# A change to a kernel

A Trainium2 kernel in Tile for eight cores. Each change is traced through the code before it is run; then its result is given, and at the end why.

## The inputs

The reference program's inputs, by name, type and shape, before any split over the cores:

~~~text
L0_attn_x: bfloat16 [8, 512, 128]
L0_ffn_gate_weight: bfloat16 [64, 128]
L0_ffn_e_bias: bfloat16 [64]
L0_ffn_w1: bfloat16 [64, 64, 128]
L0_ffn_w2: bfloat16 [64, 128, 64]
L0_ffn_w3: bfloat16 [64, 64, 128]
L0_ffn_shared_gate: bfloat16 [128, 128]
L0_ffn_shared_up: bfloat16 [128, 128]
L0_ffn_shared_down: bfloat16 [128, 128]
~~~

## The kernel

This version passes the check below.

~~~python
import ml_dtypes
import numpy as np
import concourse.bass as bass
from concourse import mybir
BF = mybir.dt.bfloat16
FP16 = mybir.dt.float16
F32 = mybir.dt.float32
ACT = mybir.ActivationFunctionType
ALU = mybir.AluOpType
AX = mybir.AxisListType
GROUPS = [list(range(8))]
def input_shard_spec():
    a = ("core_a", "core_b", "hbm")
    return {
        "L0_attn_x": (a, None, None),
        "L0_ffn_w1": (a, None, None),
        "L0_ffn_w2": (a, None, None),
        "L0_ffn_w3": (a, None, None),
    }
def kernel(tc, ins, outs):
    nc = tc.nc
    x, gate, ebias = ins["L0_attn_x"], ins["L0_ffn_gate_weight"], ins["L0_ffn_e_bias"]
    w1, w2, w3 = ins["L0_ffn_w1"], ins["L0_ffn_w2"], ins["L0_ffn_w3"]
    sg, su, sd = ins["L0_ffn_shared_gate"], ins["L0_ffn_shared_up"], ins["L0_ffn_shared_down"]
    out = outs[0]
    bf = ml_dtypes.bfloat16
    ident = np.eye(128, dtype=np.float32)
    c = np.arange(896)[None, :]
    ustep = (c - 384 >= np.arange(128)[:, None]).astype(np.float32)
    cb_np = ustep.astype(bf)
    p = np.arange(128)
    tiny = np.broadcast_to(-(np.arange(64) + 1) * 1e-20, (128, 64)).astype(np.float32)
    hmask = (p[:, None] // 8 == np.arange(16)[None, :]).astype(np.float32)
    ca_np = np.concatenate([ident.astype(bf), hmask.view(bf), hmask.astype(bf)], axis=1)
    cf_np = np.concatenate([tiny, ident], axis=1).astype(np.float32)
    lt_np = -(np.arange(9)[None, :] < np.arange(8)[:, None]).astype(np.float32)
    lt_np[:, 8] = 128.5
    ca_d = nc.inline_tensor(ca_np, name="ca_tab")
    cb_d = nc.inline_tensor(cb_np, name="cb_tab")
    cf_d = nc.inline_tensor(cf_np, name="cf_tab")
    lt_d = nc.inline_tensor(lt_np, name="lt_tab")
    wk_d = nc.dram_tensor("wk_dram", [64, 512], BF)
    xh_d = nc.dram_tensor("xh_dram", [16, 512, 8], BF)
    from contextlib import ExitStack
    BANK = 2048
    with ExitStack() as es:
        cp = es.enter_context(tc.sbuf_pool(name="const", bufs=1))
        wp = es.enter_context(tc.sbuf_pool(name="work", bufs=2))
        fb = es.enter_context(tc.sbuf_pool(name="fb", bufs=1))
        pp = es.enter_context(tc.psum_pool(name="pp", bufs=1))
        def ptile(shape, dt, tag, bank, bufs=1):
            return pp.tile(shape, dt, name=tag, tag=tag, offset=bank * BANK, bufs=bufs)
        def rt(shape, dt=F32):
            return ptile(shape, dt, "rt", 7)
        nmh = cp.tile([128, 1], F32, name="nmh")
        nc.gpsimd.memset(nmh[:], -0.5)
        euler = cp.tile([128, 1], F32, name="euler")
        nc.gpsimd.memset(euler[:], float(np.e))
        zero = cp.tile([128, 512], BF, name="zero")
        nc.vector.memset(zero[:], 0.0)
        def warm(n, width=512):
            pz = ptile([128, 512], F32, "po", 6)
            for _ in range(n):
                nc.tensor.matmul(pz[:, 0:width], zero[:, 0:128], zero[:, 0:width], start=True, stop=True)
        ones = cp.tile([128, 1], BF, name="ones")
        nc.gpsimd.memset(ones[:], 1.0)
        mean_w = cp.tile([128, 1], BF, name="mean_w")
        nc.gpsimd.memset(mean_w[:], 1.0 / 512)
        xm = cp.tile([128, 4, 16, 128], BF, name="xm")
        nc.vector.memset(xm[:, 0, 8:16], 0.0)
        nc.vector.memset(xm[:, 1], 0.0)
        nc.gpsimd.memset(xm[:, 2:4], 0.0)
        warm(5)
        ca = cp.tile([128, 176], BF, name="ca")
        nc.scalar.dma_start(out=ca[:], in_=ca_d[:, :])
        x_sb = cp.tile([128, 4, 128], BF, name="x_sb")
        nc.sync.dma_start(out=x_sb[:], in_=x[0].rearrange("(k p) d -> p k d", p=128))
        cf = cp.tile([128, 192], F32, name="cf")
        nc.sync.dma_start(out=cf[:], in_=cf_d[:, :])
        idb = ca[:, 0:128]
        hmb = ca[:, 160:176]
        hm = ca[:, 128:160].bitcast(F32)
        tiny_t, idf = cf[:, 0:64], cf[:, 64:192]
        graw = cp.tile([64, 128], BF, name="graw")
        nc.sync.dma_start(out=graw[:], in_=gate[:, :])
        w13raw = cp.tile([128, 2, 4, 128], BF, name="w13raw")
        w2raw = cp.tile([128, 8, 64], BF, name="w2raw")
        nc.sync.dma_start(out=w13raw[:, 0], in_=w1.rearrange("e f h -> (e f) h").rearrange("(q p) h -> p q h", p=128))
        nc.sync.dma_start(out=w13raw[:, 1], in_=w3.rearrange("e f h -> (e f) h").rearrange("(q p) h -> p q h", p=128))
        nc.sync.dma_start(out=w2raw[:], in_=w2.rearrange("e h f -> h e f"))
        eb_b = cp.tile([128, 64], BF, name="eb_b")
        nc.sync.dma_start(out=eb_b[:], in_=ebias[:].unsqueeze(0).broadcast_to([128, 64]))
        sraw = cp.tile([128, 3, 128], BF, name="sraw")
        nc.sync.dma_start(out=sraw[:, 0], in_=sg[:, :])
        nc.sync.dma_start(out=sraw[:, 1], in_=su[:, :])
        nc.sync.dma_start(out=sraw[:, 2], in_=sd[:, :])
        cb = cp.tile([128, 896], BF, name="cb")
        nc.sync.dma_start(out=cb[:], in_=cb_d[:, 0:896])
        ust = cb[:, 0:896]
        pid = nc.sync.partition_id()
        lt = cp.tile([64, 9], F32, name="lt")
        nc.sync.dma_start(out=lt[:], in_=lt_d[bass.ds(pid, 1), :].broadcast_to([64, 9]))
        xT = cp.tile([128, 512], BF, name="xT")
        pts2 = [ptile([128, 256], BF, "tt", 4, 2) for _ in range(2)]
        for k in range(4):
            nc.tensor.transpose(pts2[k // 2][:, (k % 2) * 128 : (k % 2 + 1) * 128], x_sb[:, k], idb)
        pmu = rt([128, 1])
        for k in range(4):
            nc.tensor.matmul(pmu[:], x_sb[:, k], mean_w[:], start=(k == 0), stop=(k == 3))
        nc.vector.tensor_copy(xT[:, 0:256], pts2[0][:])
        nc.scalar.copy(xT[:, 256:512], pts2[1][:])
        wbc = cp.tile([128, 32, 512], BF, name="wbc")
        xsq = wbc[:, 31]
        nc.scalar.activation(xsq, xT[:], ACT.Square)
        def mask(eng, s, h):
            eng.tensor_scalar(xm[:, s, h], xT[:, s * 128 : (s + 1) * 128], hm[:, h : h + 1], None, ALU.mult)
        for h in list(range(8, 16)) + list(range(8)):
            s0 = 0 if h >= 8 else 1
            nc.sync.dma_start(
                out=xm[8 * h : 8 * h + 8, s0:4, h],
                in_=xT[8 * h : 8 * h + 8, s0 * 128 : 512].rearrange("p (s t) -> p s t", t=128),
            )
        for h in range(2):
            mask(nc.vector, 0, h)
        warm(2)
        musum = cp.tile([128, 1], F32, name="musum")
        muf = cp.tile([128, 16], F32, name="muf")
        mub = cp.tile([128, 2, 16], BF, name="mub")
        nc.vector.tensor_copy(musum[:], pmu[:])
        nc.vector.tensor_scalar(muf[:], hm, musum[:], None, ALU.mult)
        nc.vector.tensor_copy(mub[:, 0], muf[:])
        nc.vector.tensor_tensor(mub[:, 1], muf[:], mub[:, 0], ALU.subtract)
        mu2 = cp.tile([128, 16], BF, name="mu2")
        nc.gpsimd.tensor_tensor(mu2[:], mub[:, 0], mub[:, 0], ALU.mult)
        for h in range(2, 8):
            mask(nc.vector, 0, h)
        scr = wbc[:, 24:30].bitcast(F32).rearrange("p (c a) b -> p c (a b)", a=2)
        sco, prd, slow = scr[:, 0], scr[:, 1], scr[:, 2].rearrange("p (s d) -> p s d", s=4)
        bad = cp.tile([128, 64], BF, name="bad")
        badr = cp.tile([128, 1], BF, name="badr")
        c156 = cp.tile([128, 128], BF, name="c156")
        nc.gpsimd.memset(c156[:], 156.0)
        flag = cp.tile([128, 1], mybir.dt.int32, name="flag")
        nc.gpsimd.memset(slow, 0.0)
        mone = cp.tile([128, 1], F32, name="mone")
        nc.gpsimd.memset(mone[:], -1.0)
        def range_check(pnrm):
            for k in range(4):
                nc.tensor.matmul(pnrm[:, k], xsq[:, k * 128 : (k + 1) * 128], hmb, start=True, stop=False)
                nc.tensor.matmul(pnrm[:, k], c156[:], mu2[:], start=False, stop=True)
            nc.vector.tensor_scalar(bad[:], pnrm.rearrange("p k h -> p (k h)"), 75.0, 0.0, ALU.is_gt, ALU.add, accum_out=badr[:])
        def range_flag():
            pf = rt([128, 1])
            nc.tensor.matmul(pf[:], c156[:], badr[:], start=True, stop=True)
            nc.vector.tensor_copy(flag[:], pf[:])
        def slow_attention():
            rv = nc.gpsimd.value_load(flag[0:1, 0:1], min_val=0, max_val=156 * 128 * 64)
            with tc.If(rv > 0):
                g = nc.gpsimd
                kb = wbc[:, 0:8].rearrange("p a (b d) -> p (a b) d", d=8)
                kc = wbc[:, 8:24].bitcast(F32).rearrange("p (d a) b -> p d (a b)", a=2)
                def tree(v, n, op):
                    while n > 1:
                        n //= 2
                        if op == ALU.add:
                            g.tensor_tensor(v[..., 0:n], v[..., 0:n], v[..., n : 2 * n], ALU.add)
                        else:
                            g.tensor_tensor(v[..., 0:n], v[..., 0:n], v[..., n : 2 * n], ALU.subtract)
                            g.tensor_scalar(v[..., 0:n], v[..., 0:n], 0.0, None, ALU.max)
                            g.tensor_tensor(v[..., 0:n], v[..., 0:n], v[..., n : 2 * n], ALU.add)
                g.dma_start(out=xh_d.rearrange("h (k p) d -> p k h d", p=128)[:, 0], in_=x_sb[:, 0].rearrange("p (h d) -> p h d", d=8))
                for k in range(1, 4):
                    g.dma_start(out=xh_d.rearrange("h (k p) d -> p k h d", p=128)[:, k], in_=x_sb[:, k].rearrange("p (h d) -> p h d", d=8))
                for h in range(16):
                    g.dma_start(out=kb, in_=xh_d[h : h + 1].broadcast_to([128, 512, 8]))
                    km = fb.tile([128, 8], F32, name="km")
                    g.tensor_copy(kc, kb.rearrange("p k d -> p d k"))
                    tree(kc, 512, ALU.add)
                    g.tensor_scalar(km[:], kc[:, :, 0], 1.0 / 512, None, ALU.mult)
                    g.tensor_tensor(kc, kb.rearrange("p k d -> p d k"), km[:].unsqueeze(2).broadcast_to([128, 8, 512]), ALU.subtract)
                    q = fb.tile([128, 8], F32, name="q")
                    o8 = fb.tile([128, 8], F32, name="o8")
                    for s in range(4):
                        g.tensor_tensor(q[:], x_sb[:, s, h * 8 : h * 8 + 8], km[:], ALU.subtract)
                        g.tensor_scalar(sco, kc[:, 0], q[:, 0:1], None, ALU.mult)
                        for d in range(1, 8):
                            g.tensor_scalar(prd, kc[:, d], q[:, d : d + 1], None, ALU.mult)
                            g.tensor_tensor(sco, sco, prd, ALU.add)
                        g.tensor_copy(prd, sco)
                        tree(prd, 512, ALU.max)
                        g.tensor_scalar(sco, sco, prd[:, 0:1], -87.0, ALU.subtract, ALU.max)
                        g.tensor_tensor(sco, euler[:].broadcast_to([128, 512]), sco, ALU.pow)
                        for d in range(8):
                            g.tensor_tensor(prd, sco, kb[:, :, d], ALU.mult)
                            tree(prd, 512, ALU.add)
                            g.tensor_copy(o8[:, d : d + 1], prd[:, 0:1])
                        tree(sco, 512, ALU.add)
                        g.tensor_tensor(sco[:, 0:1], sco[:, 0:1], mone[:], ALU.pow)
                        g.tensor_scalar(slow[:, s, h * 8 : h * 8 + 8], o8[:], sco[:, 0:1], None, ALU.mult)
        V = cp.tile([128, 64, 9], FP16, name="V")
        ck = cp.tile([128, 64], F32, name="ck")
        PE = {mybir.EngineType.PE}
        def prep_values():
            pk2 = rt([128, 2, 4, 16])
            pkey = pk2[:, 0]
            for k in range(4):
                for c in range(2):
                    nc.tensor.matmul(pkey[:, k], xT[:, k * 128 : (k + 1) * 128], mub[:, c], start=(c == 0), stop=(c == 1))
            nc.scalar.activation(ck[:], pkey.rearrange("p k h -> p (k h)"), ACT.Exp, scale=-1.0)
            nc.vector.tensor_copy(V[:, :, 8], ck[:])
            nc.vector.tensor_tensor(
                V[:, :, 0:8],
                x_sb[:].rearrange("p k (h d) -> p (k h) d", d=8),
                ck[:].unsqueeze(2).broadcast_to([128, 64, 8]),
                ALU.mult,
            )
            range_check(pk2[:, 1])
        wmine = cp.tile([128, 3, 512], BF, name="wmine")
        wall = cp.tile([128, 8, 3, 512], BF, name="wall")
        sT = cp.tile([128, 3, 128], BF, name="sT")
        gT = cp.tile([128, 64], F32, name="gT")
        ebp = cp.tile([128, 64], F32, name="ebp")
        def prep_weights():
            for m in range(3):
                ptw = rt([128, 512], BF)
                for q in range(4):
                    src = w13raw[:, m, q] if m < 2 else w2raw[:].rearrange("p e f -> p (e f)")[:, q * 128 : (q + 1) * 128]
                    nc.tensor.transpose(ptw[:, q * 128 : (q + 1) * 128], src, idb)
                    if q == 1:
                        yield
                nc.vector.tensor_copy(wmine[:, m], ptw[:])
                yield
            pts = rt([128, 512], BF)
            for m in range(3):
                nc.tensor.transpose(pts[:, m * 128 : (m + 1) * 128], sraw[:, m], idb)
            nc.tensor.transpose(pts[:, 384:448], graw[:], idb[0:64, 0:64])
            yield
            nc.vector.tensor_copy(sT[:], pts[:, 0:384].rearrange("p (a b) -> p a b", a=3))
            nc.vector.tensor_copy(gT[:], pts[:, 384:448])
            nc.vector.tensor_scalar(ebp[:], eb_b[:], 0.5, None, ALU.add)
            yield
            with tc.collective(replica_groups=GROUPS, shared_outs=[wall[:]], sems=1) as cc:
                (recv,) = cc.sems
                cc.remote_dma_broadcast_einops(
                    wall[:].rearrange("p r m f -> p r (m f)"),
                    wmine[:].rearrange("p m f -> p (m f)"),
                    remote_sem=recv,
                    repeat="R p f -> S p R f",
                )
                yield
                cc.wait_inc(recv, 16, acquire=[wall[:]])
            yield
        x1 = cp.tile([128, 4, 128], F32, name="x1")
        x1T = cp.tile([128, 512], BF, name="x1T")
        Msel = cp.tile([128, 4, 64], BF, name="Msel")
        wTs = cp.tile([64, 512], F32, name="wTs")
        estash = cp.tile([128, 6, 16, 128], BF, name="estash")
        stash_ix = {(1, 0): 0, (2, 0): 1, (3, 0): 2, (2, 1): 3, (3, 1): 4, (3, 2): 5}
        def ln_stats(src):
            st = wp.tile([128, 6], F32, name="st")
            nc.vector.bn_stats(st[:], src)
            mv = wp.tile([128, 2], F32, name="mv", bufs=3)
            nc.vector.bn_aggr(mv[:], st[:])
            ve = wp.tile([128, 1], F32, name="ve")
            rs = wp.tile([128, 1], F32, name="rs", bufs=3)
            nc.gpsimd.tensor_scalar(ve[:], mv[:, 1:2], 1.0, 1e-5, ALU.mult, ALU.add)
            nc.gpsimd.tensor_tensor(rs[:], ve[:], nmh[:], ALU.pow)
            return mv, rs
        def layernorm(dst, src):
            mv, rs = ln_stats(src)
            nc.vector.tensor_scalar(dst, src, mv[:, 0:1], rs[:], ALU.subtract, ALU.mult)
        units = [(s_, h0, nh) for s_, nh in ((0, 2), (1, 2), (2, 4), (3, 8)) for h0 in range(0, 16, nh)]
        def scores(s, h0, nh):
            nk = 4 - s
            w = nh * 128
            ps = ptile([128, 1024], F32, "S", 0, 2)
            for jj in range(nk):
                for c in range(0, w, 512):
                    c1 = min(w, c + 512)
                    nc.tensor.matmul(
                        ps[:, jj * w + c : jj * w + c1],
                        xT[:, (s + jj) * 128 : (s + jj + 1) * 128],
                        xm[:, s, h0 : h0 + nh].rearrange("p h t -> p (h t)")[:, c:c1],
                        start=True,
                        stop=True,
                    )
            es_t = wp.tile([128, 1024], BF, name="es_t", bufs=5)
            nc.scalar.activation(es_t[:, 0 : nk * w], ps[:, 0 : nk * w], ACT.Exp)
            return es_t
        def keep_transposed(s, h0, nh, es_t):
            nk = 4 - s
            if nk == 1:
                return
            ptt = ptile([128, nk - 1, nh, 128], BF, "tt", 4, 2)
            for jj in range(1, nk):
                for i in range(nh):
                    nc.tensor.transpose(ptt[:, jj - 1, i], es_t[:, (jj * nh + i) * 128 : (jj * nh + i + 1) * 128], idb)
            i0 = stash_ix[(s + 1, s)]
            nc.vector.tensor_copy(estash[:, i0 : i0 + nk - 1, h0 : h0 + nh], ptt[:])
        def pv(s, h0, nh, es_t, po):
            for i in range(nh):
                h = h0 + i
                for j in range(4):
                    lhs = (
                        es_t[:, ((j - s) * nh + i) * 128 : ((j - s) * nh + i + 1) * 128]
                        if j >= s
                        else estash[:, stash_ix[(s, j)], h]
                    )
                    nc.tensor.matmul(po[:, h], lhs, V[:, j * 16 + h], start=(j == 0), stop=(j == 3))
        def route(s, po):
            rc = wp.tile([128, 16], F32, name="rc")
            nc.vector.reciprocal(rc[:], po[:, :, 8])
            att = wp.tile([128, 128], F32, name="att")
            nc.vector.tensor_tensor(
                att[:].rearrange("p (h d) -> p h d", d=8),
                po[:, :, 0:8],
                rc[:].unsqueeze(2).broadcast_to([128, 16, 8]),
                ALU.mult,
            )
            nc.vector.copy_predicated(att[:], flag[:].broadcast_to([128, 128]), slow[:, s])
            yield 0
            ys = wp.tile([128, 128], F32, name="ys", bufs=3)
            nc.vector.tensor_tensor(ys[:], att[:], x_sb[:, s], ALU.add)
            mv, rs = ln_stats(ys[:])
            yield 1
            nc.vector.tensor_scalar(x1[:, s], ys[:], mv[:, 0:1], rs[:], ALU.subtract, ALU.mult)
            yield 2
            p1 = ptile([128, 128], F32, "po", 6) if s == 3 else rt([128, 128])
            nc.tensor.transpose(p1[:], x1[:, s], idf)
            yield 3
            x1Tf = wp.tile([128, 128], F32, name="x1Tf")
            if s >= 2:
                nc.scalar.copy(x1Tf[:], p1[:])
                nc.scalar.copy(x1T[:, s * 128 : (s + 1) * 128], p1[:])
            else:
                nc.vector.tensor_copy(x1Tf[:], p1[:])
                nc.gpsimd.tensor_copy(x1T[:, s * 128 : (s + 1) * 128], x1Tf[:])
            yield 4
            pl = rt([128, 64])
            nc.tensor.matmul(pl[:], x1Tf[:], gT[:], start=True, stop=True)
            th = wp.tile([128, 64], F32, name="th", bufs=3)
            nc.scalar.activation(th[:], pl[:], ACT.Tanh, scale=0.5)
            sc = wp.tile([128, 64], F32, name="sc", bufs=3)
            nc.gpsimd.tensor_scalar(sc[:], th[:], 0.5, 0.5, ALU.mult, ALU.add)
            yield 5
            sfc = wp.tile([128, 64], F32, name="sfc")
            nc.vector.scalar_tensor_tensor(sfc[:], th[:], 0.5, ebp[:], ALU.mult, ALU.add)
            m8 = wp.tile([128, 8, 8], F32, name="m8")
            for gidx in range(8):
                nc.vector.max(m8[:, gidx], sfc[:, gidx * 8 : (gidx + 1) * 8])
            gs = wp.tile([128, 8], F32, name="gs")
            nc.vector.tensor_tensor(gs[:], m8[:, :, 0], m8[:, :, 1], ALU.add)
            gm = wp.tile([128, 8], F32, name="gm")
            nc.vector.max(gm[:], gs[:])
            yield 6
            tmp = wp.tile([128, 64], F32, name="tmp", bufs=3)
            nc.vector.scalar_tensor_tensor(
                tmp[:].rearrange("p (a b) -> p a b", b=8),
                gs[:].unsqueeze(2).broadcast_to([128, 8, 8]),
                gm[:, 3:4],
                sfc[:].rearrange("p (a b) -> p a b", b=8),
                ALU.is_ge,
                ALU.mult,
            )
            nc.vector.tensor_tensor(tmp[:], tmp[:], tiny_t, ALU.add)
            t8 = wp.tile([128, 8], F32, name="t8", bufs=3)
            nc.vector.max(t8[:], tmp[:])
            nc.vector.tensor_scalar(Msel[:, s], tmp[:], t8[:, 7:8], None, ALU.is_ge)
            yield 7
            wu = wp.tile([128, 64], F32, name="wu", bufs=3)
            den = wp.tile([128, 1], F32, name="den")
            nc.vector.scalar_tensor_tensor(wu[:], tmp[:], t8[:, 7:8], sc[:], ALU.is_ge, ALU.mult, accum_out=den[:])
            nc.vector.tensor_scalar(den[:], den[:], 1e-20, 0.4, ALU.add, ALU.mult)
            nc.vector.reciprocal(den[:], den[:])
            (nc.gpsimd if s == 0 else nc.vector).tensor_scalar(wu[:], wu[:], den[:], None, ALU.mult)
            yield 8
            pw = rt([64, 128])
            nc.tensor.transpose(pw[:], wu[:], idf)
            yield 9
            nc.scalar.copy(wTs[:, s * 128 : (s + 1) * 128], pw[:])
            yield 10
        prs = cp.tile([128, 17, 2, 512], BF, name="prs")
        def wtile(j, m):
            return sT[:, m] if j == 32 else wall[:, j // 4, m, (j % 4) * 128 : (j % 4 + 1) * 128]
        ffn_units = [(q, t) for t in range(2) for q in range(17)]
        gu = {}
        def ffn_mm(k, fill=0):
            q, t = ffn_units[k]
            tok = slice(256 * t, 256 * t + 256)
            n = 2 if q < 16 else 1
            pair = []
            for m in range(2):
                pm = ptile([128, 2, 256], F32, "G", 4, 2) if m == 0 else ptile([128, 2, 256], F32, "U", 0, 4)
                for _ in range(fill):
                    nc.tensor.matmul(pm[:].rearrange("p a b -> p (a b)"), zero[:, 0:128], zero[:], start=True, stop=True)
                for i in range(n):
                    nc.tensor.matmul(pm[:, i], wtile(2 * q + i, m), x1T[:, tok], start=True, stop=True)
                pair.append(pm)
            gu[k] = pair
        def ffn_act(k, pool):
            q, t = ffn_units[k]
            tok = slice(256 * t, 256 * t + 256)
            n = 2 if q < 16 else 1
            pg, pu = gu.pop(k)
            sl = wp.tile([128, 2, 256], BF, name="sl", bufs=4)
            nc.scalar.activation(sl[:, 0:n], pg[:, 0:n], ACT.Silu)
            if pool:
                ub = wp.tile([128, 2, 256], BF, name="ub", bufs=3)
                nc.scalar.copy(ub[:, 0:n], pu[:, 0:n])
                nc.gpsimd.tensor_tensor(prs[:, q, 0:n, tok], ub[:, 0:n], sl[:, 0:n], ALU.mult)
            else:
                nc.vector.tensor_tensor(prs[:, q, 0:n, tok], pu[:, 0:n], sl[:, 0:n], ALU.mult)
        pws = prep_weights()
        R = {}
        pre = {10: [0], 11: [0], 18: [1], 19: [1], 22: [2]}
        plan = {8: [0], 10: [0], 11: [0], 12: [0], 13: [0], 14: [0], 16: [1], 18: [1], 19: [1], 20: [2], 21: [1], 22: [3, 2]}
        mixed = {mybir.EngineType.PE, mybir.EngineType.Activation, mybir.EngineType.DVE, mybir.EngineType.Pool}
        with tc.manual_schedule(engines=mixed):
            ets = {0: scores(*units[0])}
            prep_values()
            ets[1] = scores(*units[1])
            warm(2)
            po = {}
            for n in range(len(units) + 1):
                if n == 1:
                    range_flag()
                if n == 4:
                    slow_attention()
                for b in pre.get(n, []):
                    next(R[b])
                if n + 2 < len(units):
                    ets[n + 2] = scores(*units[n + 2])
                if n < 1:
                    warm(1)
                if n < len(units):
                    keep_transposed(*units[n], ets[n])
                if n >= 21:
                    ffn_mm(n - 21, 1)
                if n > 0:
                    u = units[n - 1]
                    if u[1] == 0:
                        po[u[0]] = ptile([128, 16, 9], F32, "po", 6)
                    pv(*u, ets.pop(n - 1), po[u[0]])
                    if n == len(units) or units[n][0] != u[0]:
                        R[u[0]] = route(u[0], po[u[0]])
                        next(R[u[0]])
                for b in plan.get(n, []):
                    next(R[b])
                if 2 <= n < 11 or n == 20:
                    next(pws)
            ffn_act(0, True)
            ffn_mm(2, 1)
            next(R[1])
            next(R[2])
            next(R[2])
            ffn_act(1, True)
            ffn_mm(3, 1)
            next(R[3])
            next(R[3])
            next(R[3])
            next(R[3])
            ffn_act(2, True)
            next(R[2])
            next(R[2])
            ffn_mm(4, 1)
            ffn_act(3, True)
            ffn_mm(5, 1)
            next(R[3])
            next(R[3])
            pn = ptile([64, 1], F32, "po", 6)
            for s in range(4):
                nc.tensor.matmul(pn[:], Msel[:, s], ones[:], start=(s == 0), stop=(s == 3))
            cmine = cp.tile([64, 1], F32, name="cmine")
            nc.vector.tensor_copy(cmine[:], pn[:])
            call = cp.tile([64, 9, 1], F32, name="call")
            nc.gpsimd.memset(call[:, 8], 1.0)
            with tc.collective(replica_groups=GROUPS, shared_outs=[call[:, 0:8]], sems=1) as cc:
                (recv,) = cc.sems
                cc.remote_dma_broadcast_einops(call[:, 0:8], cmine[:], remote_sem=recv, repeat="R p f -> S p R f")
                pc = ptile([64, 512], F32, "po", 6)
                for s in range(4):
                    nc.tensor.matmul(pc[:], Msel[:, s], ust[:, 384 - 128 * s : 896 - 128 * s], start=(s == 0), stop=(s == 3))
                ffn_act(4, True)
                for b in (1, 2, 3):
                    next(R[b])
                for b in range(4):
                    next(R[b])
                    next(R[b])
                ffn_act(5, False)
                ffn_mm(6, 1)
                ffn_mm(7)
                cc.wait_inc(recv, 16, acquire=[call[:, 0:8]])
            cl = cp.tile([64, 9], F32, name="cl")
            thr = cp.tile([64, 1], F32, name="thr")
            nc.vector.scalar_tensor_tensor(
                cl[:], call[:].rearrange("p r f -> p (r f)"), 1.0, lt[:], ALU.mult, ALU.mult, accum_out=thr[:]
            )
            wk = cp.tile([64, 512], BF, name="wk")
            nc.vector.scalar_tensor_tensor(wk[:], pc[:], thr[:], wTs[:], ALU.is_le, ALU.mult)
            nc.sync.dma_start(out=wk_d[:, :], in_=wk[:])
            for t in range(2):
                for q0, q1 in ((0, 3), (3, 8), (8, 16)):
                    for h in range(2):
                        nc.sync.dma_start(
                            out=wbc[64 * h : 64 * h + 64, 2 * q0 : 2 * q1, 256 * t : 256 * t + 256],
                            in_=wk_d[4 * q0 : 4 * q1, 256 * t : 256 * t + 256]
                            .rearrange("(j e) t -> e j t", e=2)[h]
                            .unsqueeze(0)
                            .broadcast_to([64, 2 * (q1 - q0), 256]),
                        )
            fin = cp.tile([128, 4, 128], BF, name="fin")
            every = cp.tile([128, 4, 8, 128], BF, name="every")
            pwts = {}
            def weigh(q, t, pool):
                pw_ = wp.tile([128, 2, 256], BF, name="pwp" if pool else "pwt", bufs=5 if pool else 13)
                tok = slice(256 * t, 256 * t + 256)
                (nc.gpsimd if pool else nc.vector).tensor_tensor(pw_[:], prs[:, q, :, tok], wbc[:, 2 * q : 2 * q + 2, tok], ALU.mult)
                pwts[q, t] = pw_
            def open_acc(n):
                acc = ptile([128, 2, 128], F32, "pacc", 6, 2)
                w = n * 128
                nc.tensor.matmul(
                    acc[:].rearrange("p a b -> p (a b)")[:, 0:w], zero[:, 0:128], zero[:, 0:w], start=True, stop=False, skip_group_check=True
                )
                return acc
            def ffn_out(q, t, blocks, acc, last=False):
                for i in range(2 if q < 16 else 1):
                    for n, s in enumerate(blocks):
                        lhs = pwts[q, t][:, i, s * 128 : (s + 1) * 128] if q < 16 else prs[:, 16, 0, 256 * t + s * 128 : 256 * t + (s + 1) * 128]
                        nc.tensor.matmul(acc[:, n], lhs, wtile(2 * q + i, 2), start=False, stop=last, skip_group_check=True)
            def finish(acc, blocks):
                k = len(blocks)
                y2 = wp.tile([128, 2, 128], F32, name="y2")
                nc.vector.tensor_tensor(y2[:, 0:k], acc[:, 0:k], x1[:, blocks[0] : blocks[0] + k], ALU.add)
                stats = [ln_stats(y2[:, i]) for i in range(k)]
                for i, (mv, rs) in enumerate(stats):
                    nc.vector.tensor_scalar(fin[:, blocks[i]], y2[:, i], mv[:, 0:1], rs[:], ALU.subtract, ALU.mult)
            def send(cc, b, sem):
                cc.remote_dma_broadcast_einops(every[:, b], fin[:, b], remote_sem=sem, repeat="R p f -> S p R f")
            def store(b):
                nc.sync.dma_start(out=out.rearrange("r (k p) d -> k p r d", p=128)[b], in_=every[:, b])
            order = [16] + list(range(16))
            on_pool = lambda q: q % 4 == 3
            acc0 = None
            m = 0
            for k in range(6, 34):
                if k + 2 < 34:
                    ffn_mm(k + 2)
                ffn_act(k, k % 4 == 1)
                if k >= 14:
                    if m < 16:
                        weigh(m, 0, on_pool(m))
                    if acc0 is None:
                        acc0 = open_acc(2)
                    if k == 20:
                        ffn_out(16, 0, (0, 1), acc0)
                    if m >= 3 and m - 3 < 16:
                        ffn_out(m - 3, 0, (0, 1), acc0, m - 3 == 15)
                    m += 1
            finish(acc0, (0, 1))
            for q in (3, 7, 11, 15):
                weigh(q, 1, True)
            acc2 = open_acc(1)
            ffn_out(16, 1, (0,), acc2)
            with tc.collective(replica_groups=GROUPS, shared_outs=[every[:, 0:2]], sems=1) as cc:
                (recv,) = cc.sems
                send(cc, 0, recv)
                send(cc, 1, recv)
                for q in range(16):
                    if not on_pool(q):
                        weigh(q, 1, False)
                    ffn_out(q, 1, (0,), acc2, q == 15)
                cc.wait_inc(recv, 32, acquire=[every[:, 0:2]])
            store(0)
            store(1)
            acc3 = open_acc(1)
            with tc.collective(replica_groups=GROUPS, shared_outs=[every[:, 2], every[:, 3]], sems=2) as cc:
                recv2, recv3 = cc.sems
                finish(acc2, (2,))
                for q in order:
                    ffn_out(q, 1, (1,), acc3, q == 15)
                send(cc, 2, recv2)
                finish(acc3, (3,))
                send(cc, 3, recv3)
                cc.wait_inc(recv2, 16, acquire=[every[:, 2]])
                store(2)
                cc.wait_inc(recv3, 16, acquire=[every[:, 3]])
            store(3)
~~~

## The check

Each version is built for the chip and then run in the instruction-level simulator with its race detector on. The run must end, and the outputs must be finite and agree with the reference within bounds. A version can fail by a data race, a semaphore race, a deadlock, NaN or inf, wrong values, a read of memory that it has not written, or a refusal by the build. The simulator fills memory that was never written with NaN and refuses most reads of bytes that still belong to an earlier tile. Tile gives a tile its slot at its first write; tiles of one tag take their slots in the order in which the code first writes them, while other ready work may be reordered; a deadlock over slots is found when the kernel is built. The race detector takes semaphore waits and drains, with what follows from them, as order. Queue order serves between TensorE's matmuls and transposes, except in the row-tile case below; on another engine it does not order a compute instruction's write after an earlier compute instruction's read, whatever the distance. It also counts as data races, when nothing orders them, two engines on one PSUM bank and 32-partition quadrant, reads included; two matmuls from different row tiles of one tiling mode into one bank and quadrant; and two Pool instructions in which different Q7 cores both read or both write the same 16 partitions, the cores being counted from each operand's start partition. A wait on an engine's compute instruction covers its earlier compute instructions. Most reads of SBUF or PSUM bytes last written under another tensor's name are refused, padding included.

## Change 1, to the kernel above

~~~diff
--- before.py
+++ after.py
@@ -51,7 +51,8 @@
         def ptile(shape, dt, tag, bank, bufs=1):
             return pp.tile(shape, dt, name=tag, tag=tag, offset=bank * BANK, bufs=bufs)
         def rt(shape, dt=F32):
-            return ptile(shape, dt, "rt", 7)
+            return ptile(shape, dt, f"rt{flip[0]}", 7 - flip[0])
+        flip = [0]
         nmh = cp.tile([128, 1], F32, name="nmh")
         nc.gpsimd.memset(nmh[:], -0.5)
         euler = cp.tile([128, 1], F32, name="euler")
@@ -148,7 +149,7 @@
             for k in range(4):
                 nc.tensor.matmul(pnrm[:, k], xsq[:, k * 128 : (k + 1) * 128], hmb, start=True, stop=False)
                 nc.tensor.matmul(pnrm[:, k], c156[:], mu2[:], start=False, stop=True)
-            nc.vector.tensor_scalar(bad[:], pnrm.rearrange("p k h -> p (k h)"), 75.0, 0.0, ALU.is_gt, ALU.add, accum_out=badr[:])
+            nc.vector.tensor_scalar(bad[:], pnrm[:].rearrange("p k h -> p (k h)"), 75.0, 0.0, ALU.is_gt, ALU.add, accum_out=badr[:])
         def range_flag():
             pf = rt([128, 1])
             nc.tensor.matmul(pf[:], c156[:], badr[:], start=True, stop=True)
@@ -201,12 +202,12 @@
         ck = cp.tile([128, 64], F32, name="ck")
         PE = {mybir.EngineType.PE}
         def prep_values():
-            pk2 = rt([128, 2, 4, 16])
-            pkey = pk2[:, 0]
+            pkey = rt([128, 4, 16])
             for k in range(4):
                 for c in range(2):
                     nc.tensor.matmul(pkey[:, k], xT[:, k * 128 : (k + 1) * 128], mub[:, c], start=(c == 0), stop=(c == 1))
-            nc.scalar.activation(ck[:], pkey.rearrange("p k h -> p (k h)"), ACT.Exp, scale=-1.0)
+            pnrm = rt([128, 4, 16])
+            nc.scalar.activation(ck[:], pkey[:].rearrange("p k h -> p (k h)"), ACT.Exp, scale=-1.0)
             nc.vector.tensor_copy(V[:, :, 8], ck[:])
             nc.vector.tensor_tensor(
                 V[:, :, 0:8],
@@ -214,7 +215,7 @@
                 ck[:].unsqueeze(2).broadcast_to([128, 64, 8]),
                 ALU.mult,
             )
-            range_check(pk2[:, 1])
+            range_check(pnrm)
         wmine = cp.tile([128, 3, 512], BF, name="wmine")
         wall = cp.tile([128, 8, 3, 512], BF, name="wall")
         sT = cp.tile([128, 3, 128], BF, name="sT")
@@ -325,16 +326,12 @@
             yield 1
             nc.vector.tensor_scalar(x1[:, s], ys[:], mv[:, 0:1], rs[:], ALU.subtract, ALU.mult)
             yield 2
-            p1 = ptile([128, 128], F32, "po", 6) if s == 3 else rt([128, 128])
+            p1 = rt([128, 128])
             nc.tensor.transpose(p1[:], x1[:, s], idf)
             yield 3
             x1Tf = wp.tile([128, 128], F32, name="x1Tf")
-            if s >= 2:
-                nc.scalar.copy(x1Tf[:], p1[:])
-                nc.scalar.copy(x1T[:, s * 128 : (s + 1) * 128], p1[:])
-            else:
-                nc.vector.tensor_copy(x1Tf[:], p1[:])
-                nc.gpsimd.tensor_copy(x1T[:, s * 128 : (s + 1) * 128], x1Tf[:])
+            nc.scalar.copy(x1Tf[:], p1[:])
+            nc.scalar.copy(x1T[:, s * 128 : (s + 1) * 128], p1[:])
             yield 4
             pl = rt([128, 64])
             nc.tensor.matmul(pl[:], x1Tf[:], gT[:], start=True, stop=True)
@@ -412,14 +409,13 @@
                 nc.vector.tensor_tensor(prs[:, q, 0:n, tok], pu[:, 0:n], sl[:, 0:n], ALU.mult)
         pws = prep_weights()
         R = {}
-        pre = {10: [0], 11: [0], 18: [1], 19: [1], 22: [2]}
-        plan = {8: [0], 10: [0], 11: [0], 12: [0], 13: [0], 14: [0], 16: [1], 18: [1], 19: [1], 20: [2], 21: [1], 22: [3, 2]}
+        pre = {}
+        plan = {8: [0], 9: [0], 10: [0, 0], 11: [0], 12: [0], 13: [0], 14: [0], 16: [1], 17: [1], 18: [1, 1], 19: [1], 20: [2, 1], 21: [2, 1], 22: [3, 2]}
         mixed = {mybir.EngineType.PE, mybir.EngineType.Activation, mybir.EngineType.DVE, mybir.EngineType.Pool}
         with tc.manual_schedule(engines=mixed):
             ets = {0: scores(*units[0])}
+            ets[1] = scores(*units[1])
             prep_values()
-            ets[1] = scores(*units[1])
-            warm(2)
             po = {}
             for n in range(len(units) + 1):
                 if n == 1:
@@ -430,8 +426,6 @@
                     next(R[b])
                 if n + 2 < len(units):
                     ets[n + 2] = scores(*units[n + 2])
-                if n < 1:
-                    warm(1)
                 if n < len(units):
                     keep_transposed(*units[n], ets[n])
                 if n >= 21:
@@ -439,7 +433,8 @@
                 if n > 0:
                     u = units[n - 1]
                     if u[1] == 0:
-                        po[u[0]] = ptile([128, 16, 9], F32, "po", 6)
+                        flip[0] = u[0] % 2
+                        po[u[0]] = ptile([128, 16, 9], F32, f"po{flip[0]}", 6 + flip[0])
                     pv(*u, ets.pop(n - 1), po[u[0]])
                     if n == len(units) or units[n][0] != u[0]:
                         R[u[0]] = route(u[0], po[u[0]])
@@ -448,9 +443,9 @@
                     next(R[b])
                 if 2 <= n < 11 or n == 20:
                     next(pws)
+            flip[0] = 0
             ffn_act(0, True)
             ffn_mm(2, 1)
-            next(R[1])
             next(R[2])
             next(R[2])
             ffn_act(1, True)
~~~

### Trace

1. Hunks, in order.
 - `rt` now uses tag `rt{flip[0]}` at bank `7 - flip[0]`, and `flip = [0]` is added.
 - `range_check` indexes its argument with `pnrm[:]`.
 - `prep_values` splits `pk2` into two `[128, 4, 16]` rt tiles, `pkey` and `pnrm`.
 - `p1` is always an rt tile, and ACT makes both copies for every s.
 - `pre` is emptied and `plan` rewritten. `scores(*units[1])` moves before `prep_values()`, and `warm(2)` and `warm(1)` go.
 - `po` gets tag `po{flip[0]}` at bank `6 + flip[0]`, with `flip[0] = u[0] % 2`.
 - `flip[0] = 0` is set after the loop, and one `next(R[1])` goes.

2. Name and shape checks. `flip` is assigned before the first `rt` call (`pmu`). `pnrm` is a tile, so `pnrm[:].rearrange(...)` forms a `[128, 64]` view, which matches `bad`. `pkey[:]` matches `ck` in the same way. Each tile takes 256 bytes per partition, inside one 2 KiB bank.

3. `prep_values` with flip 0: `pkey` and `pnrm` share tag rt0, bank 7, one slot. `pnrm = rt(...)` is called before the Exp reads `pkey`. Does that evict `pkey`? The slot is taken at first write, which is in `range_check`. That PE write waits for the ACT Exp, and the Exp depends only on earlier matmuls. Then `range_flag` at n=1 writes `pf` in the same slot after DVE has read `pnrm`. This closes, and it also removes DVE and PE sharing one tile there.

4. Flip times. Units: eight for s=0 (0-7), eight for s=1 (8-15), four for s=2 (16-19), two for s=3 (20, 21). `u[1] == 0` holds at n=1, 9, 17 and 21, so flip is 0, 1, 0, 1 and then 0 after the loop. Hence po0 is at bank 6, po1 at 7, po0 at 6, po1 at 7.

5. Route 0. n=8: yields 0 and 1, where `att` is the last read of bank 6. n=9: 2. n=10: 3 and 4, where `p1` is rt1 at bank 6. n=11: 5, with `pl` in rt1. n=12, 13, 14: 6, 7, 8. While s=1 accumulates in bank 7, route 0 uses bank 6, so no bank is shared.

6. Route 1. n=16: 0, 1. n=17: 2, and s=2 opens bank 6, whose last reader was `th` at n=11. n=18: 3 and 4, `p1` in rt0 at bank 7, after po1 was read at n=16. n=19: 5. n=20: 6. n=21: 7, and s=3 opens bank 7, whose last reader was `th` at n=19. Route 1 is at yield 7 on leaving the loop, so removing `next(R[1])` keeps the count.

7. Routes 2 and 3. Route 2: n=20 gives 0 and 1, n=21 gives 2, n=22 gives 3 with `p1` in rt1 at bank 6. After the loop flip is 0. Route 2 advances to 4 (copies) and 5 (`pl` in rt0, bank 7; po1 of s=3 was read by route 3's yield 0 at n=22). Route 3 goes from 1 to 5 in four calls, using bank 7. Two more calls each bring routes 2 and 3 to 7, so `Msel` is complete before `pn`. `pn` at bank 6 follows route 2's ACT copies of `p1`. The calls for `b in (1, 2, 3)` reach 8, and the last pairs reach 10, writing all of `wTs`.

8. `prep_weights` also uses rt. `next(pws)` runs at n=2..10 and at 20. The three `ptw` pairs take n=2 to 7, `pts` is written at n=8 (rt0, bank 7), and its DVE copies to `sT` and `gT` come at n=9. But at n=9 `pv(unit 8)` comes first in the code and writes po1, also bank 7. Are the weights overwritten before they are copied?

9. If po1's slot waits for the release of `pts`, PE stalls in `pv` until DVE has run both copies. Does DVE then need anything behind that `pv`? Before the copies at n=9 DVE has `keep_transposed(unit 9)`, whose transposes precede `pv` on PE, and route 0's x1, which needs the GpSimd `rs` issued at n=8. Nothing there depends on `pv(unit 8)`. The wait graph has no cycle.

10. Does a later-coded read hold an earlier-coded first write inside `manual_schedule`? The passing code already depends on it: `wu` has `bufs=3`. The calls for b = 1, 2, 3 write three further `wu` tiles while route 0's is still to be read by the `pw` transpose in the following loop. That is DVE waiting for a PE read later in the code, in the same block. For `pts` and po1 the tags differ and share only the address. The printed lines do not show how the pool relates overlapping offsets of two tags. Tags `S`/`U` and `tt`/`G` also overlap by offset, but in code order. This remains the uncertain point.

11. Bank conflicts. Once the copies are done, po1 owns bank 7 until n=16 and every rt tile in that span is in bank 6. The Trainium skill's PSUM page says two engines on one bank and quadrant collide, reads included. The DVE copies of `pts` and the `pv` matmuls are exactly such a pair, separated only by the release wait of step 9.

12. ACT copies. `nc.scalar.copy(x1Tf[:], p1[:])` reads PSUM and writes fp32 SBUF; the second writes bf16 SBUF. Both are legal on ScalarE. x1T for s=0 is written at n=10 and for s=1 at n=18, before `ffn_mm(0)` at n=21. The Pool copy goes, and its order passes to ACT waits.

13. Reordered front. `scores(units[1])` needs xm heads 2 and 3 of s=0, which DVE masks wrote above. S has two slots, so for its slot the third scores call at n=0 waits only for unit 0's Exp. The removed `warm` calls wrote tiles that nothing reads.

14. Pool depths: `sc`, `t8` and `tmp` hold routes 1 to 3 at most, three slots. `x1Tf` has two, and each is read at the next step. `gT` is written at n=9 and read at n=11.

15. Weighing: all bank alternation is consistent. The riskiest access is po1's first write at n=9 over `pts`. It is closed by DVE's `nc.vector.tensor_copy(gT[:], pts[:, 384:448])`, which can run without that write, provided release covers overlapping tags. If it did not, this write and the DVE copies would be an unordered pair on one bank, the bank conflict of step 11. The forecast is a pass.

Verdict before the run: it passes the check (chance of passing: 66 in 100).

### Result

The version passed the check.

## Why change 1 passed

A near version deadlocked:

~~~text
concourse.bass_interp.DeadlockException: Deadlock detected!
Tile rt1_10662 (needed by I-10663, InstMatmult from kernel.py::375) is waiting for a slot of tag 'rt1' (without tag= or offset=, a tile's tag is its name) of pool 'pp' (bufs=1); live tiles on the bytes of that tag's free slots: po_10634.
Tile wu_10668 (needed by I-10670, InstTensorScalarPtr from kernel.py::369) is waiting for a slot of tag 'wu' (without tag= or offset=, a tile's tag is its name) of pool 'work' (bufs=3); all of that tag's slots are held by wu_10208, wu_10644, wu_10656.
If the tiles on a line above must be live at the same time, raise bufs= for their tag or give some of them another tag.
[cut]
~~~

From that version to this one:

~~~diff
--- before.py
+++ after.py
@@ -444,6 +444,8 @@
                 if 2 <= n < 11 or n == 20:
                     next(pws)
+            flip[0] = 0
             ffn_act(0, True)
             ffn_mm(2, 1)
+            next(R[2])
             next(R[2])
             ffn_act(1, True)
~~~

The easiest place to break is after the unit loop, where `pc = ptile([64, 512], F32, "po", 6)` holds bank 6 from its matmuls until `wk` reads it. `wk` also reads `wTs`, which `nc.scalar.copy(wTs[:, s * 128 : (s + 1) * 128], pw[:])` fills from the `pw` tiles. All four `pw` transposes are therefore needed while `pc` is live, so they must sit elsewhere.

The line `flip[0] = 0` after the loop puts them in `rt0`, bank 7.

The near version lacks that line. The s=3 units leave `flip[0]` at 1, so `rt` gives tag `rt1` at bank 6. Its message shows `rt1_10662` waiting on bytes held by `po_10634`: counted from the diff's hunk headers, line 375 is the `pw` transpose; the first one coded after `pc` is route 0's, and `pc` is the `po` tile then live. `pw` waits for `pc`'s release, that for `wk`, and `wk` for `pw`.

The `wu` line follows from this: `wu_10208`, the oldest and so route 0's, cannot be released until that transpose runs.

The hunk's other line also matters. With one call fewer, route 2 stands at yield 6 at `pn`, before `Msel[:, 2]` is written, and ends at 9, before its `wTs` copy. The build stopped first, so this was not run.

Rule, from the message: a tile waits for live tiles of any tag on its bytes.

On a chip. No chip run of this version is shown, and a pass in the simulator leaves that open.

The trace in hindsight. The forecast was right. Step 7 decided it: its yield counts recount correctly (routes 2 and 3 at 7 before `pn`, all four at 10), and it places late rt tiles in bank 7. It never sets the `pw` tiles against the live `pc`, the real risk; step 15 names `po1` over `pts` instead.

Step 3 is false in "it also removes DVE and PE sharing one tile there". PE still writes `pnrm` and DVE still reads it. What ended is ACT's Exp and DVE's check reading one tile, `pk2`.

Step 10's doubt, on which step 15's forecast was conditional, is settled: the near message shows overlapping bytes tracked across tags, and the pass shows that `pts` and `po1` do not deadlock.

To carry over. When PSUM tiles alternate banks through a mutable index, check its value after the loop, and check that no tile needed to release a live accumulator is placed on that accumulator's bank.
